# A change to a kernel

A Trainium2 kernel in raw Bass. Each change is traced through the code before it is run; then its result is given, and at the end why.

## The inputs

From the reference program:

~~~python
kernel_name = 'mk_gnn_resnorm_d2_gnn_r8_f32ec6'
~~~

The reference program's inputs, by name, type and shape:

~~~text
x: float32 [6250, 256]
src: int32 [106250]
dst: int32 [106250]
edge_weight1: float32 [106250, 1]
L0_gnn_mW1: float32 [513, 256]
L0_gnn_mb1: float32 [256]
L0_gnn_ln_g: float32 [256]
L0_gnn_ln_b: float32 [256]
L0_gnn_mW2: float32 [256, 256]
L0_gnn_mb2: float32 [256]
L0_gnn_uW1: float32 [512, 256]
L0_gnn_ub1: float32 [256]
L0_gnn_uW2: float32 [256, 256]
L0_gnn_ub2: float32 [256]
L1_gnn_W: float32 [256, 256]
L1_gnn_b: float32 [256]
~~~

## The kernel

This version passes the check below. Parts that the changes do not touch are left out, as marked.

~~~python
import concourse.bass as bass
from concourse import mybir
from contextlib import ExitStack
N = 6250
D = 256
E = 106250
P = 128
H = D // P
LN_EPS = 1e-5
QT = 4
TILES = -(-E // P)
CHUNKS = -(-TILES // P)
FULL = E // P
REST = E - FULL * P
NB = 125
BLOCKS = N // NB
QUADS = -(-(TILES + BLOCKS - 1) // QT)
VISITS = QUADS * QT
ROWS = N + NB
PAD = N
SUMROWS = 50 * P
TABLES = QT
PARTS = 3
CW = D + 1
ROUND = 1.5 * 2.0 ** 23
MAGIC = 0x5F3759DF
# ... lines 27 to 32 stand in the diff
    ALU = mybir.AluOpType
    ACT = mybir.ActivationFunctionType
    AX = mybir.AxisListType
    p_tab = nc.dram_tensor("p_tab", (ROWS, D), f32, kind="Internal").ap()
    rec_tab = nc.dram_tensor("rec_tab", (CHUNKS * P * P, 3), f32, kind="Internal").ap()
    x1_tab = nc.dram_tensor("x1_tab", (ROWS, D), f32, kind="Internal").ap()
    sums = [nc.dram_tensor(f"sum_{r}", (SUMROWS, D), f32, kind="Internal").ap() for r in range(TABLES)]
    with ExitStack() as ctx:
        def sb(name, shape, dt=f32):
            return ctx.enter_context(nc.sbuf_tensor(name, shape, dt))
        def sem(name):
            return ctx.enter_context(nc.semaphore(name))
        ident = sb("ident", [P, P])
# ... lines 46 to 52 left out
        nodes = sb("nodes", [P, NB], bf16)
# ... lines 54 to 56 left out
        u2 = sb("u2", [P, H, D])
        wl = sb("wl", [P, H, D])
        wt = sb("wt", [P, H, D])
        b1b = sb("b1b", [P, D])
        b2r = sb("b2r", [P, D], bf16)
        ub1b = sb("ub1b", [P, D])
# ... lines 63 to 84 stand in the diff
            for m in shape:
                n *= m
# ... lines 87 to 93 stand in the diff
            return ap[0:parts]
        gat = cut([2, QT, D])
        act = cut([2, QT, D])
        zt = cut([2, H, QT * P])
        msg = cut([2, QT, CW + 3])
        tot = cut([2, QT, D])
# ... lines 100 to 106 stand in the diff
        pick = cut([2, 2, VISITS])
        vdst = cut([VISITS])
        wrest = cut([2, VISITS])
        viota = cut([VISITS])
        at_[0] = 0
        blk = cut([2, TABLES, D])
        half = cut([2, 2, D])
        agg = cut([2, D])
# ... lines 115 to 125 left out
        w1cp = sb("w1cp", [P, PARTS, D], bf16)
        b2f = sb("b2f", [P, 3, D])
        b2p = sb("b2p", [P, PARTS, D], bf16)
        scr = sb("scr", [P, QT, P])
        idx = sb("idx", [P, 2, QT], i32)
# ... lines 131 to 135 left out
        sidx = sb("sidx", [P, 2, QT], i32)
# ... lines 137 to 139 left out
        tnum_i = sb("tnum_i", [P, CHUNKS], i32)
        viota_i = sb("viota_i", [P, VISITS], i32)
        tnum = sb("tnum", [P, CHUNKS])
# ... lines 143 to 146 left out
        down = sb("down", [P, CHUNKS + 1])
        down_i = sb("down_i", [P, 1], i32)
        scratch = big[:, :, :, :].rearrange("p j k d -> p (j k d)").bitcast(f32)
        W_ALL = CHUNKS * P
        f_blk, f_mask, f_pos, f_cum0, f_cum1 = (scratch[:, i * W_ALL:(i + 1) * W_ALL] for i in range(5))
        f_cum = (f_cum0, f_cum1)
        f_pos_i = scratch[:, 5 * W_ALL:6 * W_ALL].bitcast(i32)
# ... lines 154 to 156 left out
        f_slot_i = sb("f_slot_i", [P, 1], i32)
        f_slot = sb("f_slot", [P, 3])
        ps = ctx.enter_context(nc.psum_tensor("ps", [P, 7, 512], f32))
        psh = ctx.enter_context(nc.psum_tensor("psh", [P, QT, P], bf16))
        PM, PZ, PP, PK = 0, 2, 4, 6
        def flat(ap):
            return ap.rearrange("p a b -> p (a b)")
# ... lines 164 to 168 left out
        s_const, s_constc, s_zeroed, s_pad = sem("s_const"), sem("s_constc"), sem("s_zeroed"), sem("s_pad")
        s_edges, s_weights, s_tables = sem("s_edges"), sem("s_weights"), sem("s_tables")
        s_ends, s_tile, s_prev, s_range = sem("s_ends"), sem("s_tile"), sem("s_prev"), sem("s_range")
        s_done_g, s_count, s_blk, s_pick, s_picked, s_visit = (sem("s_done_g"), sem("s_count"), sem("s_blk"),
                                                               sem("s_pick"), sem("s_picked"), sem("s_visit"))
        s_bias, s_wpart, s_wrow, s_wtr, s_wt = sem("s_bias"), sem("s_wpart"), sem("s_wrow"), sem("s_wtr"), sem("s_wt")
        s_xload = [sem(f"s_xload{i}") for i in range(XSLOTS)]
        s_xt, s_xtev, s_pqmm, s_prow, s_q1, s_qr, s_q2, s_q3 = (
            sem("s_xt"), sem("s_xtev"), sem("s_pqmm"), sem("s_prow"), sem("s_q1"), sem("s_qr"), sem("s_q2"), sem("s_q3"))
        s_pst = [sem("s_pst0"), sem("s_pst1")]
        s_turn_pool, s_turn_dve, s_turn_act = sem("s_turn_pool"), sem("s_turn_dve"), sem("s_turn_act")
        s_down, s_flag, f_ends, f_tile, f_prev, f_range = (sem("s_down"), sem("s_flag"), sem("f_ends"), sem("f_tile"),
                                                           sem("f_prev"), sem("f_range"))
        f_seq, f_count, f_based, f_ready, f_copied, f_done, f_load, f_back = (
# ... lines 183 to 191 stand in the diff
        k = [{n: sem(f"b{l}_{n}") for n in BLOCK} for l in range(2)]
        block = ctx.enter_context(nc.Block())
        def steps(eng, n, lag, step, ahead=0, by=2, slots=2):
            lo = max(4, (lag + 3) // by * by)
            hi = (n - ahead) // by * by
            for q in range(-ahead, lo):
                step(q, q % slots)
            with eng.Fori(lo // by, hi // by) as it:
                for k_ in range(by):
                    step(it * by + k_, k_ % slots)
            for q in range(hi, n + lag):
                step(q, q % slots)
        def live(q, n):
            return not isinstance(q, int) or 0 <= q < n
        def half_count(q):
            return q // 2 + 1
        def later(q, n):
            return not isinstance(q, int) or q >= n
        def inverse_root(dve, v, w, sem_, at, beside=lambda i: None):
            nc.vector.tensor_scalar(w[2].bitcast(i32), v.bitcast(i32), 1, None, ALU.logical_shift_right)\
                .then_inc(sem_, 1)
            nc.vector.tensor_scalar(w[1], v, -0.5, None, ALU.mult).then_inc(sem_, 1)
            beside(0)
            dve.wait_ge(sem_, at + 1)
            nc.vector.tensor_scalar(w[3].bitcast(i32), w[2].bitcast(i32), -1.0, float(MAGIC), ALU.mult, ALU.add)\
                .then_inc(sem_, 1)
            beside(1)
            for i in range(NEWTON):
                dve.wait_ge(sem_, at + 3 + 3 * i)
                nc.vector.tensor_tensor(w[2], w[3], w[3], ALU.mult).then_inc(sem_, 1)
                beside(2 + 3 * i)
                dve.wait_ge(sem_, at + 4 + 3 * i)
                nc.vector.tensor_tensor(w[0], w[2], w[1], ALU.mult).then_inc(sem_, 1)
                beside(3 + 3 * i)
                dve.wait_ge(sem_, at + 5 + 3 * i)
                nc.vector.scalar_tensor_tensor(out=w[3], in0=w[0], scalar=1.5, in1=w[3], op0=ALU.add, op1=ALU.mult)\
# ... lines 228 to 236 left out
        def _(sp):
# ... lines 238 to 283 left out
            sp.dma_start(big[NB:P, :, :, :].rearrange("p j k d -> p j (k d)"),
                         w1cp[0:PARTS, :, :].rearrange("p k d -> p (k d)").unsqueeze(1)
                         .to_broadcast([PARTS, BLOCKS, PARTS * D])).then_inc(s_wrow, 16)
            sp.wait_ge(e[0]["qexp"], QUADS)
            for g in range(BLOCKS // GROUP):
                for a, z in SPLIT:
                    sp.dma_start(rows[a:z, g * GROUP:(g + 1) * GROUP, 0:D], by_place(x, g)[a:z]).then_inc(s_xrows, 16)
            sp.wait_ge(e[0]["added"], 16 * QT * QUADS)
            def load_0(q, par):
                if later(q, 2):
                    sp.wait_ge(k[0]["half"], q - 1)
                for r in range(TABLES):
                    sp.dma_start(blk[:, par, r, :], sums[r][bass.ds(q * NB, P), :]).then_inc(k[0][f"load{par}"], 16)
# ... lines 297 to 305 left out
            def load_1(q, par):
                if later(q, 2):
                    sp.wait_ge(k[1]["res"], q - 1)
                sp.dma_start(xin[:, par, :], x1_tab[bass.ds(q * NB, P), :]).then_inc(k[1][f"load{par}"], 16)
            sp.wait_ge(e[1]["acc"], QUADS * QT)
# ... lines 311 to 314 left out
        def _(pool):
            nc.gpsimd.memset(loaded[:, 0:2, CHUNKS - 1, :].bitcast(i32), PAD).then_inc(s_pad, 2)
            nc.gpsimd.memset(loaded[:, 2, CHUNKS - 1, :], 0.0).then_inc(s_pad, 1)
            nc.gpsimd.memset(zeros[:, :], 0.0).then_inc(s_zeroed, 1)
            nc.gpsimd.memset(ident[:, :], 0.0).then_inc(s_constc, 1)
# ... lines 320 to 325 left out
            nc.gpsimd.iota(tnum_i[:, :], pattern=[[P, CHUNKS]], base=0, channel_multiplier=1).then_inc(s_constc, 1)
            nc.gpsimd.iota(viota_i[:, :], pattern=[[1, VISITS]], base=0, channel_multiplier=0).then_inc(s_constc, 1)
            pool.wait_ge(s_constc, 7)
            for mat, op, fill, base in ((ident, ALU.not_equal, 1.0, 0), (lower, ALU.is_gt, 0.0, 0),
# ... lines 330 to 337 left out
            nc.gpsimd.tensor_copy(identh[:, :], ident[:, :]).then_inc(s_const, 1)
            nc.gpsimd.tensor_copy(nodes[:, :], viota_i[:, 0:NB]).then_inc(s_const, 1)
            with pool.If(tiles_down(pool) > 0):
                pool.wait_ge(f_ready, 5)
                def place(c):
                    nc.gpsimd.tensor_copy(f_slot_i[:, :], f_pos_i[:, bass.ds(c, 1)]).then_inc(f_copied, 1)
                    nc.gpsimd.tensor_copy(f_slot[:, :], f_rec[:, bass.ds(c, 1), :].rearrange("p a d -> p (a d)"))\
                        .then_inc(f_copied, 1)
                    pool.wait_ge(f_copied, 2 * (c + 1))
                    pool.sem_inc(s_turn_pool, 1)
                    pool.indirect_dma_start(
                        out=rec_tab[:, :], out_offset=bass.IndirectOffsetOnAxis(ap=f_slot_i[:, 0:1], axis=0),
                        in_=f_slot[:, :], in_offset=None).then_inc(f_done, 16)
                place(0)
                with pool.Fori(1, W_ALL) as c:
                    pool.wait_ge(f_done, 16 * c)
                    pool.sem_inc(s_turn_pool, 1)
                    place(c)
# ... lines 356 to 376 stand in the diff
                if later(q, 1):
                    pool.wait_ge(e[0]["added"], q * (16 * QT))
                pool.sem_inc(s_turn_pool, 1)
                for u in range(QT):
                    pool.indirect_dma_start(
# ... lines 382 to 388 stand in the diff
                if live(q - 2, QUADS):
                    add(q - 2, par)
            steps(pool, QUADS, 2, step_0, ahead=1, by=4)
            pool.wait_ge(s_xrows, STORES)
            def copy_x(q, par):
                if later(q, 2):
                    pool.wait_ge(k[0]["cols"], q - 1)
                    pool.sem_inc(s_turn_pool, 1)
                nc.gpsimd.tensor_copy(xin[0:NB, par, :], rows[0:NB, bass.ds(q, 1), 0:D]
                                      .rearrange("p a d -> p (a d)")).then_inc(k[0]["xcopy"], 1)
# ... lines 399 to 405 stand in the diff
            pe.wait_ge(s_weights, 16 * 15)
            for kd in range(H):
                for kh in range(H):
                    last = nc.tensor.transpose(ps[:, PK, (kd * H + kh) * P:(kd * H + kh + 1) * P],
                                               wl[:, kh, kd * P:(kd + 1) * P], ident[:, :])
            last.then_inc(s_wtr, 1)
            pe.wait_ge(s_wt, 1)
            def tile_before(tile, prev):
                pe.wait_ge(tile, 4)
                nc.tensor.matmul(ps[:, PK, 0:CHUNKS], nextp[:, :], thi[:, 3, :], start=True, stop=False)
                nc.tensor.matmul(ps[:, PK, 1:CHUNKS], wrap[:, :], thi[:, 3, 0:CHUNKS - 1], start=False, stop=True)\
# ... lines 417 to 419 left out
            nc.tensor.matmul(ps[:, PP, 0:1], onesf[:, :], down[:, CHUNKS:CHUNKS + 1], start=True, stop=True)\
                .then_inc(s_down, 1)
            with pe.If(tiles_down(pe) > 0):
# ... lines 423 to 427 left out
                with pe.Fori(0, BLOCKS + 1) as q:
                    counts(q)
                tile_before(f_tile, f_prev)
            HV = VISITS // 2
            for c in range(CHUNKS):
                pe.wait_ge(s_done_g, c + 1)
                for v in range(2):
                    last = nc.tensor.matmul(ps[:, v, 0:HV], onesf[:, :], pick[:, c % 2, 0, v * HV:(v + 1) * HV],
                                            start=c == 0, stop=c == CHUNKS - 1)
                last.then_inc(s_count, 1)
            pe.wait_ge(s_blk, 1)
            pe.wait_ge(s_edges, 16 * 9)
            for c in range(CHUNKS):
                pe.wait_ge(s_pick, 2 * (c + 1))
                for a in range(3):
                    edges = ends[:, a, c, :] if a < 2 else loaded[:, 2, c, :]
                    for v in range(2):
                        last = nc.tensor.matmul(ps[:, 2 * a + v, 0:HV], edges, pick[:, c % 2, 0, v * HV:(v + 1) * HV],
# ... lines 446 to 451 stand in the diff
                    if later(q, 2):
                        pe.wait_ge(s_xtev, q - 1)
                    for h in range(H):
                        last = nc.tensor.transpose(ps[:, PZ + k % 2, h * P:h * P + NB],
                                                   pxin[:, k, h * P:(h + 1) * P], ident[0:NB, 0:NB])
                    last.then_inc(s_xt, 1)
# ... lines 458 to 466 left out
            steps(pe, BLOCKS, 1, pq_step, by=XSLOTS, slots=XSLOTS)
            s = e[0]
            def hot_columns(q, par):
                pe.wait_ge(s["hot"], q + 1)
                if later(q, 1):
                    pe.wait_ge(s["hev"], q)
                for u in range(QT):
                    last = nc.tensor.transpose(psh[:, u, :], hot[:, par, u, :], identh[:, :])
                last.then_inc(s["hott"], 1)
            def keys(q, par):
                pe.wait_ge(s["keys"], q + 1)
                if later(q, 1):
                    pe.wait_ge(s["same"], q)
# ... lines 480 to 485 left out
            def sum_same(q, par):
                pe.wait_ge(s["same"], q + 1)
                pe.wait_ge(s["msg"], q + 1)
# ... lines 489 to 502 left out
            def expand(q, par, blocks_):
                pe.wait_ge(s["hev"], q + 1)
                if later(q, 1):
                    pe.wait_ge(s["pre"], 2 * q)
# ... lines 507 to 542 left out
            def columns(q, par):
                pe.wait_ge(t["xcopy"], q + 1)
                pe.wait_ge(t["agg"], q + 1)
                if later(q, 2):
                    pe.wait_ge(t["colev"], q - 1)
                for c in range(2 * H):
                    part = (xin[0:NB, par, c * P:(c + 1) * P] if c < H
                            else agg[0:NB, par, (c - H) * P:(c - H + 1) * P])
                    last = nc.tensor.transpose(ps[:, PZ + par, c * P:c * P + NB], part, ident[0:NB, 0:NB])
# ... lines 552 to 560 left out
            def hidden_columns(q, par):
# ... lines 562 to 564 left out
                for h in range(H):
                    last = nc.tensor.transpose(ps[:, PP + par, h * P:h * P + NB],
                                               hid[0:NB, par, h * P:(h + 1) * P], ident[0:NB, 0:NB])
# ... lines 568 to 576 left out
            def block_0(q, par):
                if live(q, BLOCKS):
                    columns(q, par)
                if live(q - 1, BLOCKS):
                    hidden(q - 1, 1 - par)
                if live(q - 3, BLOCKS):
                    hidden_columns(q - 3, 1 - par)
# ... lines 584 to 599 stand in the diff
                if later(q, 2):
                    pe.wait_ge(t["colev"], q - 1)
                for c in range(H):
                    last = nc.tensor.transpose(ps[:, PZ + par, c * P:c * P + NB],
                                               agg[0:NB, par, c * P:(c + 1) * P], ident[0:NB, 0:NB])
                last.then_inc(t["cols"], 1)
# ... lines 606 to 618 left out
            steps(pe, BLOCKS, 1, block_1, by=4)
        @block.scalar
        def _(ac):
            ac.wait_ge(s_wtr, 1)
            nc.scalar.activation(flat(wt[:, :, :]), ps[:, PK, :], ACT.Copy).then_inc(s_wt, 1)
            def pq_step(q, par):
# ... lines 625 to 631 left out
                if live(q - 1, BLOCKS):
                    ac.wait_ge(s_prow, q)
                    ac.sem_inc(s_turn_act, 1)
                    nc.scalar.activation(big[0:NB, bass.ds(q - 1, 1), 0, :].rearrange("p a d -> p (a d)"),
                                         ps[0:NB, PM + 1 - par, D:2 * D], ACT.Copy).then_inc(s_q1, 1)
                if live(q - 2, BLOCKS):
                    ac.wait_ge(s_qr, q - 1)
                    ac.sem_inc(s_turn_act, 1)
# ... lines 640 to 648 left out
            def silu(q, par, v):
                ac.wait_ge(s["pre"], 2 * q + v + 1)
                nc.scalar.activation(act[:, par, 2 * v:2 * v + 2, :], act[:, par, 2 * v:2 * v + 2, :], ACT.Silu)\
                    .then_inc(s["silu"], 1)
            def compare(q, par):
# ... lines 654 to 661 left out
                nc.scalar.activation(same[:, par, :, :], same[:, par, :, :], ACT.Relu, bias=onesf[:, 0:1], scale=-1.0)\
                    .then_inc(s["same"], 1)
# ... lines 664 to 669 left out
            def message(q, par):
# ... lines 671 to 673 left out
                nc.scalar.activation(msg[:, par, :, 0:D],
                                     ps[:, PM:PM + 2, :].rearrange("p b (u d) -> p (b u) d", u=2), ACT.Silu)\
                    .then_inc(s["msg"], 1)
# ... lines 677 to 732 left out
        def _(dve):
            def split(first, rest, parts, sem_, at):
                left = [first, *rest]
                nc.vector.tensor_copy(parts[0], first).then_inc(sem_, 1)
                for i in range(PARTS - 1):
                    dve.wait_ge(sem_, at + 2 * i + 1)
                    nc.vector.tensor_tensor(left[i + 1], left[i], parts[i], ALU.subtract).then_inc(sem_, 1)
                    dve.wait_ge(sem_, at + 2 * i + 2)
                    nc.vector.tensor_copy(parts[i + 1], left[i + 1]).then_inc(sem_, 1)
            dve.wait_ge(s_edges, 16 * 9)
            nc.vector.tensor_copy(ends[:, :, :, :], loaded[:, 0:2].bitcast(i32)).then_inc(s_ends, 1)
            dve.wait_ge(s_ends, 1)
            dve.wait_ge(s_const, 10)
            def find_ranges(sems_, at):
                ends_, tile, prev, range_ = sems_
                nc.vector.tensor_reduce(out=thi[:, 0, :], in_=ends[:, 1], axis=AX.X, op=ALU.min).then_inc(tile, 1)
                nc.vector.tensor_reduce(out=thi[:, 1, :], in_=ends[:, 1], axis=AX.X, op=ALU.max).then_inc(tile, 1)
                dve.wait_ge(tile, 2)
                nc.vector.tensor_scalar(thi[:, 0:2, :], thi[:, 0:2, :], 1.0 / NB, (NB - 1) / (2.0 * NB),
                                        ALU.mult, ALU.subtract).then_inc(tile, 1)
                dve.wait_ge(tile, 3)
                nc.vector.tensor_scalar(thi[:, 0:2, :], thi[:, 0:2, :], ROUND, None, ALU.add).then_inc(ends_, 1)
                dve.wait_ge(ends_, at + 1)
# ... lines 756 to 758 left out
                nc.vector.scalar_tensor_tensor(out=next_v[:, :], in0=thi[:, 3, :], scalar=1.0, in1=tnum[:, :],
                                               op0=ALU.add, op1=ALU.add).then_inc(range_, 1)
                dve.wait_ge(prev, 1)
                nc.vector.tensor_tensor(first_v[:, :], ps[:, PK, 0:CHUNKS], tnum[:, :], ALU.add).then_inc(range_, 1)
                dve.wait_ge(range_, 2)
            nc.vector.tensor_copy(viota[:, :], viota_i[:, :]).then_inc(s_ends, 1)
            find_ranges((s_ends, s_tile, s_prev, s_range), 2)
            nc.vector.tensor_tensor(down[:, 0:CHUNKS], ps[:, PK, 0:CHUNKS], thi[:, 2, :], ALU.is_gt).then_inc(s_down, 1)
# ... lines 767 to 770 left out
            nc.vector.tensor_copy(down_i[:, :], ps[:, PP, 0:1]).then_inc(s_flag, 1)
            with dve.If(tiles_down(dve) > 0):
# ... lines 773 to 776 left out
                nc.vector.tensor_scalar(f_blk, f_blk, ROUND, None, ALU.add).then_inc(f_back, 1)
                dve.wait_ge(f_back, 2)
                nc.vector.tensor_scalar(f_blk, f_blk, ROUND, None, ALU.subtract).then_inc(f_back, 1)
# ... lines 780 to 787 left out
                def block_places(q):
# ... lines 789 to 798 left out
                    dve.sem_inc(f_count, 1)
                    dve.wait_ge(f_based, q + 1)
                    then(nc.vector.scalar_tensor_tensor(out=f_run[:, 1:2], in0=ps[:, PZ, 0:1], scalar=-1.0,
                                                        in1=f_run[:, 0:1], op0=ALU.add, op1=ALU.add))
                    then(nc.vector.tensor_tensor(f_run[:, 0:1], ps[:, PZ, 1:2], f_run[:, 0:1], ALU.add))
                    then(nc.vector.tensor_scalar(f_cum[1], f_cum[0], f_run[:, 1:2], None, ALU.add))
                    then(nc.vector.tensor_tensor(f_cum[0], f_cum[1], f_mask, ALU.mult))
                    then(nc.vector.tensor_tensor(f_pos, f_pos, f_cum[0], ALU.add))
                with dve.Fori(0, BLOCKS + 1) as q:
# ... lines 808 to 810 left out
                dve.sem_inc(f_ready, 1)
                dve.wait_ge(f_load, 16)
                for a, whole in enumerate((ends[:, 0], ends[:, 1], loaded[:, 2])):
# ... lines 814 to 817 left out
            HV = VISITS // 2
            for c in range(CHUNKS):
                if c >= 2:
                    dve.wait_ge(s_count, c - 1)
                nc.vector.tensor_scalar(pick[:, c % 2, 0, :], viota[:, :], next_v[:, c:c + 1], None, ALU.is_ge)\
                    .then_inc(s_done_g, 1)
            dve.wait_ge(s_count, CHUNKS)
            nc.vector.tensor_tensor(vdst[:, :].rearrange("p (a v) -> p a v", a=2),
                                    viota[:, :].rearrange("p (a v) -> p a v", a=2), ps[:, 0:2, 0:HV], ALU.subtract)\
                .then_inc(s_blk, 1)
            for c in range(CHUNKS):
                if c >= 2:
                    dve.wait_ge(s_picked, c - 1)
                nc.vector.tensor_scalar(pick[:, c % 2, 1, :], viota[:, :], next_v[:, c:c + 1], None, ALU.is_ge)\
                    .then_inc(s_pick, 1)
                dve.wait_ge(s_pick, 2 * c + 1)
                nc.vector.scalar_tensor_tensor(out=pick[:, c % 2, 0, :], in0=viota[:, :], scalar=first_v[:, c:c + 1],
                                               in1=pick[:, c % 2, 1, :], op0=ALU.is_ge, op1=ALU.subtract)\
# ... lines 836 to 841 stand in the diff
            def halves(ap):
                return ap.rearrange("p (a v) -> p a v", a=2)
            nc.vector.tensor_copy(halves(vsrc[:, :]), picked(0)).then_inc(s_visit, 1)
            nc.vector.tensor_copy(halves(vkey[:, :]), picked(0)).then_inc(s_visit, 1)
            nc.vector.scalar_tensor_tensor(out=halves(vloc[:, :]), in0=halves(vdst[:, :]), scalar=float(-NB),
                                           in1=picked(1), op0=ALU.mult, op1=ALU.add).then_inc(s_visit, 1)
            nc.vector.tensor_copy(halves(wrest[:, 0, :]), picked(2)).then_inc(s_visit, 1)
            dve.wait_ge(s_visit, 4)
            nc.vector.tensor_scalar(pick[:, 0, 0, :], vloc[:, :], 0.0, None, ALU.is_ge).then_inc(s_visit, 1)
            dve.wait_ge(s_visit, 5)
            nc.vector.scalar_tensor_tensor(out=pick[:, 0, 1, :], in0=vloc[:, :], scalar=float(NB), in1=pick[:, 0, 0, :],
                                           op0=ALU.is_lt, op1=ALU.mult).then_inc(s_visit, 1)
            dve.wait_ge(s_visit, 6)
            nc.vector.scalar_tensor_tensor(out=pick[:, 1, 0, :], in0=vkey[:, :], scalar=float(-PAD),
                                           in1=pick[:, 0, 1, :], op0=ALU.add, op1=ALU.mult).then_inc(s_visit, 1)
            dve.wait_ge(s_visit, 7)
            nc.vector.tensor_scalar(vkey[:, :], pick[:, 1, 0, :], float(PAD), None, ALU.add).then_inc(s_visit, 1)
            dve.wait_ge(s_visit, 8)
            nc.vector.tensor_copy(vkeyh[:, 0, :], vkey[:, :]).then_inc(s_visit, 1)
            dve.wait_ge(s_visit, 9)
            nc.vector.tensor_tensor(vkeyh[:, 1, :], vkey[:, :], vkeyh[:, 0, :], ALU.subtract).then_inc(s_visit, 1)
# ... lines 863 to 868 stand in the diff
            nc.vector.tensor_scalar(b2f[:, 0, :], b2p[:, 0, :], ident[:, 0:1], None, ALU.mult).then_inc(s_range, 1)
            dve.wait_ge(s_range, 3)
            nc.vector.scalar_tensor_tensor(out=b2f[:, 1, :], in0=b2p[:, 1, :], scalar=ident[:, 1:2], in1=b2f[:, 0, :],
                                           op0=ALU.mult, op1=ALU.add).then_inc(s_range, 1)
            dve.wait_ge(s_range, 4)
            nc.vector.scalar_tensor_tensor(out=b2r[:, :], in0=b2p[:, 2, :], scalar=ident[:, 2:3], in1=b2f[:, 1, :],
                                           op0=ALU.mult, op1=ALU.add).then_inc(s_bias, 1)
            def pq_step(q, par):
                if live(q, BLOCKS):
                    dve.wait_ge(s_pqmm, q + 1)
                    if later(q, 2):
                        dve.wait_ge(s_pst[par], half_count(q - 2) * 32)
                        dve.wait_ge(s_q3, q - 1)
                    nc.vector.tensor_tensor(prow[:, par, :], ps[0:NB, PM + par, 0:D], b1b[0:NB, :], ALU.add)\
                        .then_inc(s_prow, 1)
                    dve.wait_ge(s_q1, q + 1)
                    nc.vector.tensor_tensor(qres[:, par, :], ps[0:NB, PM + par, D:2 * D],
                                            big[0:NB, bass.ds(q, 1), 0, :].rearrange("p a d -> p (a d)"),
                                            ALU.subtract).then_inc(s_qr, 1)
                if live(q - 1, BLOCKS):
                    o = 1 - par
                    dve.wait_ge(s_q2, q)
                    nc.vector.tensor_tensor(big[0:NB, bass.ds(q - 1, 1), 2, :].rearrange("p a d -> p (a d)"),
                                            qres[:, o, :], big[0:NB, bass.ds(q - 1, 1), 1, :]
# ... lines 893 to 903 stand in the diff
                    dve.wait_ge(s["sidx"], q - 1)
                    dve.sem_inc(s_turn_dve, 1)
                nc.vector.tensor_copy(key[:, par, :], vkey[:, bass.ds(q * QT, QT)])
                nc.vector.tensor_copy(keyh[:, par, :, :], vkeyh[:, :, bass.ds(q * QT, QT)]).then_inc(s["keys"], 1)
            def one_hot(q, par, u):
                if u == 0:
# ... lines 910 to 912 left out
                if u < QT:
                    nc.vector.tensor_scalar(hot[:, par, u, 0:NB], nodes[:, :], loc[:, par, u:u + 1], None,
                                            ALU.is_equal)
                else:
                    nc.vector.tensor_copy(hot[:, par, :, NB:P], vwgt[:, bass.ds(q * QT, QT), :]).then_inc(s["hot"], 1)
            def pre(q, par):
                dve.wait_ge(s[f"gat{par}"], half_count(q) * (16 * QT))
# ... lines 920 to 922 left out
                for v in range(2):
                    nc.vector.tensor_tensor(act[:, par, 2 * v:2 * v + 2, :],
                                            ps[:, PP + v, :].rearrange("p (u d) -> p u d", u=2),
                                            gat[:, par, 2 * v:2 * v + 2, :], ALU.add).then_inc(s["pre"], 1)
            def norm(q, par, beside):
# ... lines 928 to 935 left out
                nc.vector.tensor_tensor(m[:, 0], bst[:, par, :, 1], bst[:, par, :, 4], ALU.subtract).then_inc(s["mom"], 1)
                nc.vector.tensor_tensor(m[:, 1], bst[:, par, :, 1], bst[:, par, :, 4], ALU.add).then_inc(s["mom"], 1)
                nc.vector.tensor_tensor(m[:, 2], bst[:, par, :, 2], bst[:, par, :, 5], ALU.add).then_inc(s["mom"], 1)
                dve.wait_ge(s["mom"], 7 * q + 1)
                nc.vector.scalar_tensor_tensor(out=m[:, 0], in0=m[:, 0], scalar=0.25, in1=m[:, 0],
                                               op0=ALU.mult, op1=ALU.mult).then_inc(s["mom"], 1)
                dve.wait_ge(s["mom"], 7 * q + 3)
                nc.vector.tensor_scalar(m[:, 2], m[:, 2], 1.0 / D, LN_EPS, ALU.mult, ALU.add).then_inc(s["mom"], 1)
                nc.vector.tensor_scalar(m[:, 4], m[:, 1], 0.5, None, ALU.mult).then_inc(s["mom"], 1)
                beside(3)
                dve.wait_ge(s["mom"], 7 * q + 6)
                nc.vector.tensor_tensor(m[:, 3], m[:, 2], m[:, 0], ALU.add).then_inc(s["mom"], 1)
# ... lines 948 to 956 left out
            def count_before(q, par, u):
                if u == 0:
                    dve.wait_ge(s["same"], q + 1)
                    if later(q, 1):
                        dve.wait_ge(s["dup"], QT * q)
                nc.vector.tensor_tensor_reduce(out=scr[:, u, :], in0=same[:, par, u, :], in1=lower[:, :],
                                               scale=1.0, scalar=0.0, op0=ALU.mult, op1=ALU.add,
                                               accum_out=dup[:, par, u:u + 1]).then_inc(s["dup"], 1)
            def sum_rows(q, par, part):
                if part == 0:
                    nc.vector.tensor_tensor(dif[:, par, :, 0], trash[:, :], key[:, par, :], ALU.subtract)\
                        .then_inc(s["dif"], 1)
                elif part == 1:
                    dve.wait_ge(s["dup"], QT * (q + 1))
                    dve.wait_ge(s["dif"], 2 * q + 1)
                    nc.vector.scalar_tensor_tensor(out=dif[:, par, :, 1], in0=dup[:, par, :], scalar=0.5,
                                                   in1=dif[:, par, :, 0], op0=ALU.is_gt, op1=ALU.mult)\
                        .then_inc(s["dif"], 1)
                else:
# ... lines 976 to 978 left out
                    nc.vector.tensor_tensor(sidx[:, par, :], dif[:, par, :, 1], key[:, par, :], ALU.add)\
                        .then_inc(s["sidx"], 1)
            def step_0(q, par):
                o = 1 - par
                def beside(i):
                    if live(q - 1, QUADS):
# ... lines 985 to 988 left out
                            count_before(q - 1, o, 1)
                        elif 8 < i <= 10:
                            count_before(q - 1, o, i - 7)
                        elif i == 12:
                            sum_rows(q - 1, o, 1)
                        elif i == 14:
# ... lines 995 to 1001 stand in the diff
                            one_hot(q + 2, par, i - 3)
                if live(q, QUADS):
                    pre(q, par)
                if live(q, QUADS):
                    stage_keys(q, par)
                    norm(q, par, beside)
# ... lines 1008 to 1010 left out
            dve.wait_ge(s_visit, 10 + 2 * PARTS - 1)
            steps(dve, QUADS, 1, step_0, ahead=2, by=4)
            def hidden(q, par):
# ... lines 1014 to 1016 left out
                nc.vector.tensor_tensor(hpre[0:NB, par, :], ps[0:NB, PM + par, 0:D], ub1b[0:NB, :], ALU.add)\
                    .then_inc(t["hpre"], 1)
            def result(q, par, l):
                row = rows[0:NB, bass.ds(q, 1), 0:D].rearrange("p a d -> p (a d)")
                dve.wait_ge(t["omm"], q + 1)
                of = ps[0:NB, PK, par * D:(par + 1) * D] if l == 0 else ps[0:NB, PM + par, 0:D]
                nc.vector.tensor_tensor(hpre2[0:NB, par, :], of,
                                        (ub2b if l == 0 else blb)[0:NB, :], ALU.add).then_inc(t["oadd"], 1)
                dve.wait_ge(t["oadd"], q + 1)
                if l == 0:
                    dve.wait_ge(t["xcopy"], q + 1)
                    nc.vector.scalar_tensor_tensor(out=row, in0=row, scalar=2.0, in1=hpre2[0:NB, par, :],
                                                   op0=ALU.mult, op1=ALU.add).then_inc(t["res"], 1)
                else:
                    dve.wait_ge(t[f"load{par}"], half_count(q) * 16)
                    nc.vector.scalar_tensor_tensor(out=row, in0=hpre2[0:NB, par, :], scalar=0.0, in1=xin[0:NB, par, :],
                                                   op0=ALU.max, op1=ALU.add).then_inc(t["res"], 1)
                dve.wait_ge(t["res"], q + 1)
                dve.sem_inc(s_turn_dve, 1)
                nc.vector.bn_stats(bstb[:, bass.ds(q, 1), :].rearrange("p a d -> p (a d)"), row).then_inc(t["stat"], 1)
            def normalise_all():
                dve.wait_ge(t["stat"], BLOCKS)
                nc.vector.tensor_tensor(momb[:, 0], bstb[:, :, 1], bstb[:, :, 4], ALU.subtract).then_inc(t["mom"], 1)
                nc.vector.tensor_tensor(momb[:, 1], bstb[:, :, 1], bstb[:, :, 4], ALU.add).then_inc(t["mom"], 1)
                nc.vector.tensor_tensor(momb[:, 2], bstb[:, :, 2], bstb[:, :, 5], ALU.add).then_inc(t["mom"], 1)
                dve.wait_ge(t["mom"], 3)
                nc.vector.scalar_tensor_tensor(out=momb[:, 0], in0=momb[:, 0], scalar=0.25, in1=momb[:, 0],
                                               op0=ALU.mult, op1=ALU.mult).then_inc(t["mom"], 1)
                nc.vector.tensor_scalar(momb[:, 1], momb[:, 1], 0.5, None, ALU.mult).then_inc(t["mom"], 1)
                nc.vector.tensor_scalar(momb[:, 2], momb[:, 2], 1.0 / D, LN_EPS, ALU.mult, ALU.add)\
                    .then_inc(t["mom"], 1)
                dve.wait_ge(t["mom"], 6)
                nc.vector.tensor_tensor(momb[:, 2], momb[:, 2], momb[:, 0], ALU.add).then_inc(t["mom"], 1)
# ... lines 1050 to 1052 left out
                def normalise(q):
                    row = rows[0:NB, bass.ds(q, 1), 0:D].rearrange("p a d -> p (a d)")
                    nc.vector.tensor_scalar(row, row, momb[:, 1, bass.ds(q, 1)], nwb[:, 3, bass.ds(q, 1)],
                                            ALU.subtract, ALU.mult).then_inc(t["norm"], 1)
                with dve.Fori(0, BLOCKS // GROUP) as g:
# ... lines 1058 to 1060 left out
            def add_tables(q, par):
                dve.wait_ge(t[f"load{par}"], half_count(q) * (16 * TABLES))
                nc.vector.tensor_tensor(half[0:NB, par, :, :], blk[0:NB, par, 0:2, :], blk[0:NB, par, 2:4, :], ALU.add)\
# ... lines 1064 to 1067 left out
                nc.vector.tensor_tensor(agg[0:NB, par, :], half[0:NB, par, 0, :], half[0:NB, par, 1, :], ALU.add)\
                    .then_inc(t["agg"], 1)
            def block_0(q, par):
                if live(q, BLOCKS):
                    add_tables(q, par)
                if live(q - 2, BLOCKS):
                    hidden(q - 2, par)
                if live(q - 5, BLOCKS):
                    result(q - 5, 1 - par, 0)
# ... lines 1077 to 1083 stand in the diff
                dve.wait_ge(s_ones, 2)
            def one_hot_1(q, par):
                if later(q, 2):
# ... lines 1087 to 1093 stand in the diff
            def accumulate(q, par):
                to = visit_blocks(dve, q, block_regs)
                for u in range(QT):
                    row = rows[0:NB, bass.ds(to[u], 1), 0:CW].rearrange("p a d -> p (a d)")
                    dve.wait_ge(s["agg"], q * QT + u + 1)
                    if u > 0 or later(q, 1):
                        dve.wait_ge(s["acc"], q * QT + u)
                    nc.vector.tensor_tensor(row, ps[0:NB, u, 0:CW], row, ALU.add).then_inc(s["acc"], 1)
# ... lines 1102 to 1114 stand in the diff
                if later(q, 2):
                    dve.wait_ge(t["cols"], q - 1)
                nc.vector.tensor_scalar(agg[0:NB, par, :], sums_, cnt[:, 1, bass.ds(q, 1)], None, ALU.mult)\
                    .then_inc(t["agg"], 1)
            def block_1(q, par):
                if live(q, BLOCKS):
# ... lines 1121 to 1123 left out
            dve.wait_ge(s["acc"], QUADS * QT)
            nc.vector.tensor_scalar(cnt[:, 0, :], rows[0:NB, :, D], 1.0, None, ALU.max).then_inc(t["cnt"], 1)
# ... lines 1126 to 1128 left out
            steps(dve, BLOCKS, 2, block_1, by=4)
# ... lines 1130 to 1147 left out
~~~

## The check

Each version is built for the chip and then run in the instruction-level simulator with its race detector on. The run must end, and the outputs must be finite and agree with the reference within bounds. A version can fail by a data race, a semaphore race, a deadlock, NaN or inf, wrong values, a read of memory that it has not written, or a refusal by the build. The simulator fills memory that was never written with NaN and refuses most reads of bytes that still belong to an earlier tile. The race detector takes semaphore waits and drains, with what follows from them, as order. Queue order serves between TensorE's matmuls and transposes, except in the row-tile case below; on another engine it does not order a compute instruction's write after an earlier compute instruction's read, whatever the distance. It also counts as data races, when nothing orders them, two engines on one PSUM bank and 32-partition quadrant, reads included; two matmuls from different row tiles of one tiling mode into one bank and quadrant; and two Pool instructions in which different Q7 cores both read or both write the same 16 partitions, the cores being counted from each operand's start partition. A wait on an engine's compute instruction covers its earlier compute instructions. Most reads of SBUF or PSUM bytes last written under another tensor's name are refused, padding included.

## Change 1, to the kernel above

~~~diff
--- before.py
+++ after.py
@@ -27,6 +27,11 @@
 XSLOTS = 4
 NEWTON = 3
 NEWTON_OPS = 3 + 3 * NEWTON
+TILE_QUADS = -(-TILES // QT)
+RING = 64
+RING_QUADS = RING // QT
+BEHIND = BLOCKS - 1
+assert RING - BEHIND < 4 * QT
 assert BLOCKS * NB == N and SUMROWS >= N + P and REST > 0 and NB + PARTS == P and D == 256
 def gnn(nc, x, src, dst, edge_w, mW1, mb1, ln_g, ln_b, mW2, mb2, uW1, ub1, uW2, ub2, W, b, out):
     f32, i32, bf16 = mybir.dt.float32, mybir.dt.int32, mybir.dt.bfloat16
@@ -63,22 +68,31 @@
         ub2b = sb("ub2b", [P, D])
         blb = sb("blb", [P, D])
         gb = sb("gb", [P, H, 2])
-        big = sb("big", [P, BLOCKS, PARTS, D], bf16)
-        rows = big[:, :, :, :].rearrange("p j k d -> p (j k d)").bitcast(f32)\
-            .rearrange("p (j c) -> p j c", j=BLOCKS)
+        BIG_W = BLOCKS * PARTS * D // 2
+        WORK_W = 12544
+        arena = sb("arena", [P, BIG_W + WORK_W])
+        big = arena[:, 0:BIG_W].bitcast(bf16).rearrange("p (j k d) -> p j k d", j=BLOCKS, k=PARTS)
+        ROWS_W = BLOCKS * CW
+        rows = arena[:, 0:ROWS_W].rearrange("p (j c) -> p j c", j=BLOCKS)
+        ring = arena[:, ROWS_W:ROWS_W + RING * CW].rearrange("p (s c) -> p s c", s=RING)
+        SAME1 = ROWS_W + RING * CW
+        same1 = arena[:, SAME1:SAME1 + 2 * QT * NB].rearrange("p (a u n) -> p a u n", a=2, u=QT)
+        assert SAME1 + 2 * QT * NB <= BIG_W + WORK_W
         vsrc = sb("vsrc", [P, VISITS], i32)
         vkey = sb("vkey", [P, VISITS])
         vkeyh = sb("vkeyh", [P, 2, VISITS], bf16)
         vloc = sb("vloc", [P, VISITS])
         vwgt = sb("vwgt", [P, VISITS, PARTS], bf16)
         vblk = sb("vblk", [P, VISITS], i32)
+        vslot = sb("vslot", [P, VISITS], i32)
+        esrc = sb("esrc", [P, CHUNKS * P], i32)
         trash_i = sb("trash_i", [P, QT], i32)
         trash = sb("trash", [P, QT])
         bstb = sb("bstb", [NB, BLOCKS, 6])
         momb = sb("momb", [NB, 3, BLOCKS])
         nwb = sb("nwb", [NB, 4, BLOCKS])
         cnt = sb("cnt", [NB, 2, BLOCKS])
-        work = sb("work", [P, 12544])
+        work = arena[:, BIG_W:BIG_W + WORK_W]
         at_ = [0]
         def cut(shape, dt=f32, parts=P):
             n = 1
@@ -87,7 +101,7 @@
             words = n if dt != bf16 else n // 2
             ap = work[:, at_[0]:at_[0] + words]
             at_[0] += words
-            assert at_[0] <= 12544, at_[0]
+            assert at_[0] <= WORK_W, at_[0]
             ap = ap if dt == f32 else ap.bitcast(dt)
             names = "abcd"[:len(shape)]
             ap = ap.rearrange(f"p ({' '.join(names)}) -> p {' '.join(names)}", **dict(zip(names, shape)))
@@ -100,7 +114,7 @@
         same = cut([2, QT, P])
         hot = cut([2, QT, P], bf16)
         hott = cut([2, QT, P], bf16)
-        assert at_[0] <= 12544
+        assert at_[0] <= WORK_W
         at_[0] = 0
         loaded = cut([3, CHUNKS, P])
         ends = cut([2, CHUNKS, P])
@@ -183,9 +197,11 @@
             sem("f_seq"), sem("f_count"), sem("f_based"), sem("f_ready"), sem("f_copied"), sem("f_done"), sem("f_load"),
             sem("f_back"))
         s_xrows, s_x1st, s_out, s_ones = sem("s_xrows"), sem("s_x1st"), sem("s_out"), sem("s_ones")
+        s_slots, s_esrct, s_esrc = sem("s_slots"), sem("s_esrct"), sem("s_esrc")
+        s_ring = [sem(f"s_ring{i}") for i in range(4)]
         EDGE = [["staged", "gat0", "gat1", "hot", "hott", "hev", "keyt", "apart", "same", "dup", "dif", "sidx", "qexp", "pre",
                  "keys", "placed", "silu", "bst", "mom", "newt", "norm", "ztr", "zev", "mm", "msg", "ded", "tot", "added"],
-                ["staged", "gat0", "gat1", "hot", "agg", "acc"]]
+                ["hot", "agg", "acc"]]
         e = [{n: sem(f"e{l}_{n}") for n in EDGE[l]} for l in range(2)]
         BLOCK = ["load0", "load1", "xcopy", "half", "agg", "cnt", "cols", "colev", "hmm", "hpre", "hid", "hcols", "hcolev",
                  "omm", "oadd", "res", "stat", "mom", "newt", "norm"]
@@ -356,21 +372,16 @@
             pool.wait_ge(s_tables, 16 * (TABLES + 2))
             for par in (0, 1):
                 pool.wait_ge(s_pst[par], 32 * BLOCKS // 2)
-            def gather(l, table, slots):
-                def step(q, par):
-                    pool.wait_ge(e[l]["staged"], q + 1)
-                    if l == 0 and later(q, 2):
-                        pool.wait_ge(e[l]["pre"], 2 * (q - 1))
-                    for u in range(QT):
-                        if l == 1 and later(q, 2):
-                            pool.wait_ge(e[l]["agg"], (q - 2) * QT + u + 1)
-                        if u == 0 or (l == 1 and later(q, 2)):
-                            pool.sem_inc(s_turn_pool, 1)
-                        pool.indirect_dma_start(
-                            out=slots[:, par, u, 0:D], out_offset=None, in_=table[:, :],
-                            in_offset=bass.IndirectOffsetOnAxis(ap=idx[:, par, u:u + 1], axis=0))\
-                            .then_inc(e[l][f"gat{par}"], 16)
-                return step
+            def gather_0(q, par):
+                pool.wait_ge(e[0]["staged"], q + 1)
+                if later(q, 2):
+                    pool.wait_ge(e[0]["pre"], 2 * (q - 1))
+                pool.sem_inc(s_turn_pool, 1)
+                for u in range(QT):
+                    pool.indirect_dma_start(
+                        out=gat[:, par, u, 0:D], out_offset=None, in_=p_tab[:, :],
+                        in_offset=bass.IndirectOffsetOnAxis(ap=idx[:, par, u:u + 1], axis=0))\
+                        .then_inc(e[0][f"gat{par}"], 16)
             def add(q, par):
                 pool.wait_ge(e[0]["tot"], q + 1)
                 pool.wait_ge(e[0]["sidx"], q + 1)
@@ -382,7 +393,6 @@
                         out=sums[u][:, :], in_=tot[:, par, u, :], in_offset=None,
                         out_offset=bass.IndirectOffsetOnAxis(ap=sidx[:, par, u:u + 1], axis=0),
                         compute_op=ALU.add).then_inc(e[0]["added"], 16)
-            gather_0 = gather(0, p_tab, gat)
             def step_0(q, par):
                 if live(q + 1, QUADS):
                     gather_0(q + 1, 1 - par)
@@ -399,7 +409,14 @@
             steps(pool, BLOCKS, 0, copy_x)
             pool.wait_ge(s_x1st, STORES)
             pool.wait_ge(s_tables, 16 * (TABLES + 2))
-            steps(pool, QUADS, 0, gather(1, x1_tab, msg), by=4)
+            pool.wait_ge(s_esrc, 1)
+            for tile in range(TILE_QUADS * QT):
+                if tile >= RING - BEHIND:
+                    pool.wait_ge(e[1]["agg"], tile - (RING - BEHIND) + 1)
+                pool.indirect_dma_start(
+                    out=ring[:, tile % RING, 0:D], out_offset=None, in_=x1_tab[:, :],
+                    in_offset=bass.IndirectOffsetOnAxis(ap=esrc[:, tile:tile + 1], axis=0))\
+                    .then_inc(s_ring[tile // QT % 4], 16)
         @block.tensor
         def _(pe):
             pe.wait_ge(s_const, 10)
@@ -446,6 +463,9 @@
                                                 start=c == 0, stop=c == CHUNKS - 1)
                 last.then_inc(s_picked, 1)
             pe.wait_ge(s_visit, 4)
+            for c in range(CHUNKS):
+                last = nc.tensor.transpose(ps[:, PP + c // 4, c % 4 * P:(c % 4 + 1) * P], ends[:, 0, c, :], ident[:, :])
+            last.then_inc(s_esrct, 1)
             def pq_step(q, k):
                 if live(q, BLOCKS):
                     pe.wait_ge(s_xload[k], (q // XSLOTS + 1) * 32)
@@ -584,16 +604,29 @@
                 if live(q - 4, BLOCKS):
                     update(q - 4, par)
             steps(pe, BLOCKS, 4, block_0, by=4)
-            def aggregate(q, par):
+            slot_regs = [pe.alloc_register(f"pe_slot{u}") for u in range(QT)]
+            def aggregate(q, k_):
+                par = k_ % 2
+                pe.load(slot_regs, vslot[0:1, bass.ds(q * QT, QT)])
+                at = [pe.snap(reg, min_val=0, max_val=RING - 1) for reg in slot_regs]
                 pe.wait_ge(e[1]["hot"], q + 1)
-                pe.wait_ge(e[1][f"gat{par}"], half_count(q) * (16 * QT))
+                if not isinstance(q, int) or q < TILE_QUADS:
+                    pe.wait_ge(s_ring[k_], (q // 4 + 1) * (16 * QT))
                 for u in range(QT):
                     if later(q, 1):
                         pe.wait_ge(e[1]["acc"], (q - 1) * QT + u + 1)
-                    nc.tensor.matmul(ps[0:NB, u, 0:CW], same[:, par, u, 0:NB], msg[:, par, u, 0:CW],
+                    nc.tensor.matmul(ps[0:NB, u, 0:CW], same1[:, par, u, :],
+                                     ring[:, bass.ds(at[u], 1), :].rearrange("p a c -> p (a c)"),
                                      start=True, stop=True).then_inc(e[1]["agg"], 1)
+            pe.wait_ge(s_slots, 5)
             pe.wait_ge(s_ones, 1)
-            steps(pe, QUADS, 0, aggregate, by=4)
+            for q in range(4):
+                aggregate(q, q)
+            with pe.Fori(1, TILE_QUADS // 4) as it:
+                for k_ in range(4):
+                    aggregate(it * 4 + k_, k_)
+            for q in range(TILE_QUADS // 4 * 4, QUADS):
+                aggregate(q, q % 4)
             t = k[1]
             def columns_1(q, par):
                 pe.wait_ge(t["agg"], q + 1)
@@ -836,6 +869,19 @@
                     .then_inc(s_pick, 1)
             dve.wait_ge(s_blk, 1)
             nc.vector.tensor_copy(vblk[:, :], vdst[:, :]).then_inc(s_blk, 1)
+            dve.wait_ge(s_blk, 2)
+            nc.vector.tensor_tensor(viota[:, :], viota[:, :], vdst[:, :], ALU.subtract).then_inc(s_slots, 1)
+            dve.wait_ge(s_slots, 1)
+            nc.vector.tensor_scalar(wrest[:, 0, :], viota[:, :], 1.0 / RING, (RING - 1) / (2.0 * RING),
+                                    ALU.mult, ALU.subtract).then_inc(s_slots, 1)
+            dve.wait_ge(s_slots, 2)
+            nc.vector.tensor_scalar(wrest[:, 0, :], wrest[:, 0, :], ROUND, None, ALU.add).then_inc(s_slots, 1)
+            dve.wait_ge(s_slots, 3)
+            nc.vector.tensor_scalar(wrest[:, 0, :], wrest[:, 0, :], ROUND, None, ALU.subtract).then_inc(s_slots, 1)
+            dve.wait_ge(s_slots, 4)
+            nc.vector.scalar_tensor_tensor(out=vslot[:, :], in0=wrest[:, 0, :], scalar=float(-RING), in1=viota[:, :],
+                                           op0=ALU.mult, op1=ALU.add).then_inc(s_slots, 1)
+            dve.wait_ge(s_slots, 5)
             dve.wait_ge(s_picked, CHUNKS)
             def picked(a):
                 return ps[:, 2 * a:2 * a + 2, 0:HV]
@@ -863,6 +909,8 @@
             split(wrest[:, 0, :], [wrest[:, 1, :], viota[:, :]], [vwgt[:, :, i] for i in range(PARTS)], s_visit, 10)
             dve.wait_ge(s_visit, 10 + 2 * PARTS - 1)
             dve.wait_ge(s_weights, 16 * 15)
+            dve.wait_ge(s_esrct, 1)
+            nc.vector.tensor_copy(esrc[:, :], flat(ps[:, PP:PP + 2, :])[:, 0:CHUNKS * P]).then_inc(s_esrc, 1)
             split(w1cf[:, 0, :], [w1cf[:, 1, :], w1cf[:, 0, :]], [w1cp[:, i, :] for i in range(PARTS)], s_wpart, 0)
             split(b2f[:, 0, :], [b2f[:, 1, :], b2f[:, 2, :]], [b2p[:, i, :] for i in range(PARTS)], s_bias, 0)
             dve.wait_ge(s_bias, 5)
@@ -893,11 +941,11 @@
                                             .rearrange("p a d -> p (a d)"), ALU.subtract).then_inc(s_q3, 1)
             steps(dve, BLOCKS, 1, pq_step, by=4)
             s = e[0]
-            def stage(q, par, l):
-                if later(q, 2):
-                    dve.wait_ge(e[l][f"gat{par}"], half_count(q - 2) * (16 * QT))
+            def stage(q, par):
+                if later(q, 2):
+                    dve.wait_ge(s[f"gat{par}"], half_count(q - 2) * (16 * QT))
                     dve.sem_inc(s_turn_dve, 1)
-                nc.vector.tensor_copy(idx[:, par, :], vsrc[:, bass.ds(q * QT, QT)]).then_inc(e[l]["staged"], 1)
+                nc.vector.tensor_copy(idx[:, par, :], vsrc[:, bass.ds(q * QT, QT)]).then_inc(s["staged"], 1)
             def stage_keys(q, par):
                 if later(q, 2):
                     dve.wait_ge(s["keyt"], q - 1)
@@ -995,7 +1043,7 @@
                             sum_rows(q - 1, o, 2)
                     if live(q + 2, QUADS):
                         if i == 2:
-                            stage(q + 2, par, 0)
+                            stage(q + 2, par)
                             nc.vector.tensor_copy(loc[:, par, :], vloc[:, bass.ds((q + 2) * QT, QT)])\
                                 .then_inc(s["placed"], 1)
                         elif 3 <= i <= 7:
@@ -1077,7 +1125,7 @@
             steps(dve, BLOCKS, 5, block_0, by=4)
             normalise_all()
             s = e[1]
-            nc.vector.memset(msg[:, :, :, D:CW], 1.0).then_inc(s_ones, 1)
+            nc.vector.memset(ring[:, :, D:CW], 1.0).then_inc(s_ones, 1)
             def clear_rows():
                 dve.wait_ge(s_x1st, STORES)
                 nc.vector.memset(rows[0:NB, :, 0:CW], 0.0).then_inc(s_ones, 1)
@@ -1087,7 +1135,7 @@
                     dve.wait_ge(s["agg"], QT * (q - 1))
                     dve.sem_inc(s_turn_dve, 1)
                 for u in range(QT):
-                    last = nc.vector.tensor_scalar(same[:, par, u, 0:NB], nodes[:, :], vloc[:, bass.ds(q * QT + u, 1)],
+                    last = nc.vector.tensor_scalar(same1[:, par, u, :], nodes[:, :], vloc[:, bass.ds(q * QT + u, 1)],
                                                    None, ALU.is_equal)
                 last.then_inc(s["hot"], 1)
             block_regs = [dve.alloc_register(f"dve_block{u}") for u in range(QT)]
@@ -1102,13 +1150,11 @@
             def step_1(q, par):
                 if live(q + 1, QUADS):
                     one_hot_1(q + 1, 1 - par)
-                if live(q + 2, QUADS):
-                    stage(q + 2, par, 1)
                 if isinstance(q, int) and q == 0:
                     clear_rows()
                 if live(q, QUADS):
                     accumulate(q, par)
-            steps(dve, QUADS, 0, step_1, ahead=2, by=4)
+            steps(dve, QUADS, 0, step_1, ahead=1, by=4)
             t = k[1]
             def mean(q, par):
                 sums_ = rows[0:NB, bass.ds(q, 1), 0:D].rearrange("p a d -> p (a d)")
~~~

### Trace

1. Hunks in order.
   - Constants: TILES=831, CHUNKS=7, QUADS=220 and VISITS=880 stay. TILE_QUADS=208, RING=64 and BEHIND=49 are new.
   - `big`, `rows` and `work` become views of `arena`. `ring` and `same1` are added, and `rows` shrinks its stride to 257. `vslot` and `esrc` are added.
   - `cut` only changes its bound.
   - Semaphores s_slots, s_esrct, s_esrc and s_ring[4] are added; three names leave EDGE[1].
   - Pool: gather_0 stands alone, and layer 1 becomes 832 unrolled gathers into `ring`.
   - PE: seven transposes of `ends` into banks 4-5, and `aggregate` reads `ring` through registers.
   - DVE: slot arithmetic, the esrc copy, `stage` for layer 0 only, a ones memset on `ring`, one-hots in `same1`, and ahead=1.

2. Arena arithmetic. BIG_W is 50*3*256/2 = 19200 words, and as bf16 that is 38400 = 50*768. `rows` ends at 12850. `ring` takes 64*257 = 16448 words, to 29298. `same1` takes 1000 words, to 30298, under 31744. `rows`, `ring` and `same1` are disjoint. The views carry one tensor name, so no read crosses names. Growth is vslot 3520 B plus esrc 3584 B. The total cannot be formed because many allocations are left out.

3. Does the narrower `rows` disturb layer 0? The x load waits `e[0]["qexp"], QUADS`, so the expand reads of `big` are over before `rows` is written. Consumers use `rows[..., 0:D]` or `0:CW`, and CW=257 fits the stride exactly. The printed views of the fallback scratch are still words 0 to 5376 of `big`. That closes.

4. Slot values. `vdst` is visit minus the count of tiles with next_v <= visit, so viota minus vdst is the tile t. Is `viota` overwritten while pick operations still read it? The new wait is s_blk 2, the vblk copy, issued after all those DVE operations, and a wait on it covers them. Rounding: t=0 gives -0.492, so 0; t=63 gives 0.492, so 0; t=64 gives 0.508, so 1; t=830 gives 12.477, so 12 and slot 830-768=62. Each ROUND operation is a separate fp32 write. `wrest[:, 0]` is reused only after s_slots 5, and `vdst` is untouched for vloc. The results lie in 0..63, matching the snap bounds.

5. Transposes of `ends`. They write banks PP and PP+1, that is 4 and 5, the banks of picked(2). Can DVE still be reading those? PE waits s_visit 4. The four increments are vsrc, vkey, vloc and the `wrest` copy from picked(2), so the read is complete. Chunks 0-3 fill bank 4 and chunks 4-6 fill bank 5; the flat view cut to 896 columns matches. The orientation agrees with the earlier matmuls: tile on partitions in, edge on partitions out. The values are small integers, exact in fp32. DVE waits s_esrct before the copy to int32.

6. Next PE write to banks 4-5: `expand` waits "hev", which follows ACT, then PE "hott", then DVE "hot", all issued after the esrc copy on DVE. The meanwhile pq_step uses banks 0-3, so no bank conflict arises. Does something overwrite `ends` under the transposes? The first printed writer of that work range, `pre` in `act`, comes far behind in the same chain. Lines 115 to 125 are left out, so other cuts there cannot be checked.

7. Pool reads `esrc` after s_esrc 1. Tiles run 0..831; 831 is wholly padded with PAD=6250, inside ROWS=6375. Table initialisation is behind `s_tables`, which Pool waits for. `esrc` has 896 columns, so column 831 exists.

8. Reuse of a ring slot. Tile T replaces T-64, whose last visit is at most 49+(T-64)=T-15. Pool waits agg >= T-15+1 = T-14, exactly that visit's completion. T=64 waits 50, and tile 0 could be visited up to visit 49. T=831 waits 817; tile 767 ends by visit 816. The DMA cannot write a slot still read by a matmul.

9. Arrival. Visit v uses a tile t<=v, so t's quad is at most q. PE waits s_ring[k_] for (q//4+1)*64. Quad 0: 64 on sem 0. Quad 5: 128 on sem 1. Quad 207: 52*64 on sem 3. Quads 208 to 219 use tiles <=830, all waited already. Head 0..3, Fori 1..51 and tail 208..219 cover each quad once; `k_` equals q%4 and par is k_%2.

10. Could DMAs of quad q+4 fill the count for quad q on the shared semaphore? This is the hazard of two in-flight DMAs on one semaphore, named in the Trainium skill's page "DMA: Bandwidth & Descriptors". The first tile of quad q+4 is 4q+16 and waits agg >= 4q+2. That matmul is issued after PE's wait for quad q, so the later increment cannot exist then. Even tile 16 waits 2. The count is unambiguous.

11. Deadlock? For quad q PE needs tile 4q+3, whose gather waits agg >= 4q-11, while PE has already issued 4q visits. Those need acc from DVE. DVE's one_hot_1(q+1) waits agg 4q, that is quads up to q-1, whose acc dependencies belong to earlier DVE steps. With ahead=1, q=-1 makes one-hot 0 in par 0; the loop covers 4..215 and the tail 216..219, ending at one_hot_1(219). All advance.

12. Ones and stale work data. The ring memset strikes bytes once held by blk, half, agg and other layer-0 buffers. DVE has waited omm, oadd, res and stat for block 49, and omm follows PE's cols and hcols; those cover the printed readers. Pool's DMA writes wait for `s_x1st, STORES`, behind normalisation. DMA writes columns 0:256 and memset column 256, so they are disjoint. PE waits s_ones 1, the ring memset, before reading; the hot wait gives `same1`, and vslot is covered by s_slots 5.

13. End of layer 1. Block buffers may overlap `ring` and `same1`. SP loads `xin` after acc 880, and DVE writes `agg` after the same count, so every matmul is done. Every quad of gathers was waited by PE, so no DMA lands late.

14. Removed lines. `sem_inc(s_turn_pool)` and layer-1 `stage` go together with their waits; no printed line waits on the s_turn semaphores, and left-out lines cannot be checked. The gather now follows a plain wait on Pool, which orders issue. The matmul operands are fp32 in SBUF: 125 stationary columns, 257 moving, inside one bank. A register-held ring offset affects only the free dimension.

15. Weighing. No fault is found in the printed lines. The riskiest access is the gather over ring slot tile%64, closed by `pool.wait_ge(e[1]["agg"], tile - (RING - BEHIND) + 1)`, with the 15<16 assertion guarding the semaphore count. The remaining doubt is left-out cuts, the space total, and PE register use. The forecast is a pass.

Verdict before the run: it passes the check (chance of passing: 80 in 100).

### Result

The version passed the check. It also gave the right result on a Trainium2 chip.

## Why change 1 passed

A near version failed with a semaphore race:

~~~text
SemaphoreRace: PE (I-12131) waits for semaphore $160 s_ring0 >= 64, which can be met by Pool (I-978) (incremented it to 16), Pool (I-981) (incremented it to 32), Pool (I-984) (incremented it to 48), Pool (I-987) (incremented it to 64) and also by Pool (I-984) (incremented it to 48), Pool (I-987) (incremented it to 64), Pool (I-1026) (incremented it to 80), Pool (I-1029) (incremented it to 96): on hardware the wait may pass after either.
~~~

From that version to this one:

~~~diff
--- before.py
+++ after.py
@@ -32,6 +32,5 @@
 RING_QUADS = RING // QT
 BEHIND = BLOCKS - 1
-AHEAD = RING - BEHIND - 1
-assert RING == RING_QUADS * QT and AHEAD >= 2 * QT
+assert RING - BEHIND < 4 * QT
 assert BLOCKS * NB == N and SUMROWS >= N + P and REST > 0 and NB + PARTS == P and D == 256
 def gnn(nc, x, src, dst, edge_w, mW1, mb1, ln_g, ln_b, mW2, mb2, uW1, ub1, uW2, ub2, W, b, out):
@@ -413,6 +412,6 @@
             pool.wait_ge(s_esrc, 1)
             for tile in range(TILE_QUADS * QT):
-                if tile >= RING:
-                    pool.wait_ge(e[1]["agg"], tile - RING + BEHIND + 1)
+                if tile >= RING - BEHIND:
+                    pool.wait_ge(e[1]["agg"], tile - (RING - BEHIND) + 1)
                 pool.indirect_dma_start(
                     out=ring[:, tile % RING, 0:D], out_offset=None, in_=x1_tab[:, :],
~~~

The weakest place is the gather stream into `ring`. Each semaphore in `s_ring` serves quads q and q+4. PE waits `s_ring[k_], (q // 4 + 1) * (16 * QT)`. The Trainium skill's DMA page warns that with two DMAs in flight on one semaphore, the later one's increments can fill the earlier one's count.

Both versions ask for the same value, since tile - 64 + 49 + 1 and tile - 15 + 1 are both tile - 14. That covers slot reuse: tile T-64 is last visited at T-15. The near version applied it only from `tile >= RING`, so tiles 16 to 19 could be in flight beside tiles 0 to 3, all on `s_ring0`. Its message says this: `>= 64` is met by I-978, I-981, I-984 and I-987, or by I-984, I-987, I-1026 and I-1029. The last two are likely gathers of quad 4.

Here `if tile >= RING - BEHIND` starts the wait at tile 15. Tile 16 waits agg >= 2, and the first tile of quad q+4 waits 4q+2. That matmul stands on PE after the wait for quad q, so no later increment can be counted in it. The rule comes from the message and the skill page, the order from the code.

The trace in hindsight. Step 10 decided it: it asked exactly the question that the near version fails and closed it with agg >= 4q+2. Step 8 closed slot reuse with T-14. Recounted and correct are 29298 and 30298 words in step 2, 50, 817 and 816 in step 8, 52*64 in step 9, and 4q-11 and 216..219 in step 11. Steps 2, 6, 7, 12, 13 and 14 rest partly on left-out lines: other cuts of the work area, table initialisation, the rest of SP's waits, the space total. The passing check settles for the simulator that space suffices and that those overlaps are ordered; the chip run shows a right result there.

To carry over. When a ring of gathers rotates a few completion semaphores, check that the first DMA to reuse a semaphore waits on work issued after the consumer's wait for its previous use, or is ordered after the increments which that wait counts, from the first reuse of the semaphore and not only from the first reuse of the buffer slot.
